# A change to a kernel

A Trainium2 kernel in raw Bass. Each change is traced through the code before it is run; then its result is given, and at the end why.

## The kernel

This version passes the check below. Parts that the changes do not touch are left out, as marked.

~~~python
from contextlib import ExitStack
import concourse.bass as bass
from concourse import mybir
F32 = mybir.dt.float32
BF16 = mybir.dt.bfloat16
I32 = mybir.dt.int32
U32 = mybir.dt.uint32
ALU = mybir.AluOpType
ACT = mybir.ActivationFunctionType
AX_X = mybir.AxisListType.X
P = 128
BANK = 512
class Engine:
    def __init__(self, name, sem):
        self.name, self.sem, self.count, self.queue, self.reached = name, sem, 0, [], {}
    def wait(self, *tokens):
        for token in tokens:
            if token is None:
                continue
            if isinstance(token, list):
                self.wait(*token)
                continue
            sem, value, key = token
            if self.reached.get(key, 0) < value:
                self.reached[key] = value
                self.queue.append(lambda e, s=sem, v=value: e.wait_ge(s, v))
    def quiet(self, instruction, *tokens):
        self.wait(*tokens)
        self.queue.append(instruction)
    def do(self, instruction, *tokens):
        self.wait(*tokens)
        self.count += 1
        self.queue.append(lambda e: instruction(e).then_inc(self.sem, 1))
        return (self.sem, self.count, self.name)
# ... lines 35 to 37 left out
        for instruction in self.queue:
            instruction(e)
class Lane:
    def __init__(self, name, sem):
        self.name, self.sem, self.count = name, sem, 0
    def send(self, engine, instruction, *tokens):
        engine.wait(*tokens)
        self.count += 16
        engine.queue.append(lambda e: instruction(e).then_inc(self.sem, 16))
        return (self.sem, self.count, self.name)
    def last(self):
        return (self.sem, self.count, self.name) if self.count else None
class Ring:
    def __init__(self, buffers):
        self.buffers, self.free = buffers, [[] for _ in buffers]
    def __getitem__(self, i):
        return self.buffers[i % len(self.buffers)]
    def idle(self, i):
        return self.free[i % len(self.buffers)]
    def used(self, i, *tokens):
        self.free[i % len(self.buffers)] = list(tokens)
class Core:
    def __init__(self, nc, ctx):
        self.nc, self.ctx, self.lanes, self.names = nc, ctx, {}, {}
        self.pe, self.act, self.dve, self.pool, self.sp = (
            Engine(n, ctx.enter_context(nc.semaphore("done_" + n))) for n in ("pe", "act", "dve", "pool", "sp"))
        self.engines = [self.pe, self.act, self.dve, self.pool, self.sp]
        self.banks = Ring([ctx.enter_context(nc.psum_tensor(f"bank{i}", [P, BANK], F32)) for i in range(8)])
    def lane(self, name):
        if name not in self.lanes:
            self.lanes[name] = Lane(name, self.ctx.enter_context(self.nc.semaphore("dma_" + name)))
        return self.lanes[name]
    def tile(self, ctx, name, shape, dt=F32):
        self.names[name] = self.names.get(name, 0) + 1
        if self.names[name] > 1:
            name = f"{name}_v{self.names[name]}"
        return ctx.enter_context(self.nc.sbuf_tensor(name, shape, dt))
    def ring(self, ctx, name, n, shape, dt=F32):
        return Ring([self.tile(ctx, f"{name}{i}", shape, dt) for i in range(n)])
    def everyone_waits_for_everyone(self):
        ends = [e.last() for e in self.engines] + [lane.last() for lane in self.lanes.values()]
        for e in self.engines:
            e.wait(*[t for t in ends if t is not None])
def pipeline(count, schedule):
    for step in range(count + max(lag for _, lag in schedule)):
        for stage, lag in schedule:
            if 0 <= step - lag < count:
                stage(step - lag)
def inverse_root(core, scratch, variance, eps, *tokens):
    dve = core.dve
    v, half, t, y = (scratch[:, i, :] for i in range(4))
# ... lines 89 to 92 left out
    for _ in range(3):
# ... lines 94 to 97 left out
def statistics(core, stats, moments, source, n, eps, scratch, *tokens):
    dve = core.dve
    for i in range(n):
        a = dve.do(lambda e, i=i: e.bn_stats(stats[:, i, :], source(i)), *(tokens if i == 0 else ()))
    for i in range(n):
        a = dve.do(lambda e, i=i: e.bn_aggr(moments[:, i, :], stats[:, i, :]), a)
    return inverse_root(core, scratch, moments[:, 0:n, 1], eps, a)
def transpose_into(core, bank, columns, source, ident, wait, rows=P):
    for i in range(columns):
        core.pe.wait(*wait)
        wait = ()
        step = (lambda e, i=i: e.transpose(bank[:, i * rows:(i + 1) * rows], source(i), ident[0:rows, 0:rows]))
        token = core.pe.do(step) if i == columns - 1 else core.pe.quiet(step)
    return token
def build(nc, A, out, debug=None):
    B, S, D = A["L0_attn_x"].shape
# ... lines 114 to 117 left out
    KD, KF = D // P, F // P
    NM = 6 * D
    HEADS, KW = A["L1_attn_stt_energy"].shape[1], A["L1_attn_stt_energy"].shape[3]
    assert D == 2 * P and S == 1024 and CAP == 1024 and E == 16
    ctx = ExitStack()
    with ctx:
        core = Core(nc, ctx)
        pe, act, dve, pool, sp = core.engines
        banks = core.banks
        x1_dram = nc.dram_tensor("x_after_retention", [T, D], F32, kind="Internal").ap()
        xn_dram = nc.dram_tensor("moe_input", [T, D], F32, kind="Internal").ap()
        logit_dram = nc.dram_tensor("router_logits", [E, T], F32, kind="Internal").ap()
        moe_dram = nc.dram_tensor("moe_output", [T, D], F32, kind="Internal").ap()
        gate_dram = nc.dram_tensor("gates", [T, E], F32, kind="Internal").ap()
        row0_dram = nc.dram_tensor("rows_layer0", [B, 4 * D], F32, kind="Internal").ap()
        row1_dram = nc.dram_tensor("rows_layer1", [B, 5 * D], F32, kind="Internal").ap()
        TILE_T = 96
        NT = -(-S // TILE_T)
        BAND_SIZE = 1568 * P
        assert BAND_SIZE >= (TILE_T + 1) * (P + 1) * HEADS
        band_dram = [nc.dram_tensor(f"bands{i}", [NT, BAND_SIZE], F32, kind="Internal").ap() for i in range(2)]
        ident = core.tile(ctx, "ident", [P, P])
        cols = core.tile(ctx, "mod_columns", [P, 12, B])
        zero = core.tile(ctx, "zero", [P, BAND_SIZE // P])
# ... lines 142 to 146 left out
        SHIFT0, SCALE0, SHIFT1A, SCALE1A, SHIFT1B, SCALE1B = range(0, 12, 2)
        with ExitStack() as part:
# ... lines 149 to 191 left out
            dve.wait(a, got)
# ... lines 193 to 229 left out
def retention(core, A, g):
    pe, act, dve, pool, sp = core.engines
    banks, ident, cols = core.banks, g["ident"], g["cols"]
    B, S, D, T, F, E, KD, KF = (g[n] for n in ("B", "S", "D", "T", "F", "E", "KD", "KF"))
    GT = BANK
    C = GT // P
# ... lines 236 to 238 left out
    x1_dram = g["x1_dram"].rearrange("(n c p) d -> n p c d", c=C, p=P)
    xn_dram = g["xn_dram"].rearrange("(n c p) d -> n p c d", c=C, p=P)
    with ExitStack() as part:
        def tile(name, shape, dt=F32):
            return core.tile(part, name, shape, dt)
        def ring(name, n, shape):
            return core.ring(part, name, n, shape)
        w_ret, w1, w2 = tile("w_ret", [P, KD, D]), tile("w1", [P, KD, F]), tile("w2", [P, KF, D])
        w_router = tile("w_router", [P, KD, E])
        ret_bias, ln1_scale, ln1_bias, b1 = (tile(n, [P, k]) for n, k in (("ret_bias", KD), ("ln1_scale", KD), ("ln1_bias", KD), ("b1", KF)))
        router_bias = tile("router_bias", [E, 1])
        b2_row, nw_row = tile("b2_row", [P, D]), tile("nw_row", [P, D])
        half = tile("half", [P, GT])
        x, rows = ring("x", 6, [P, C, D]), ring("rows", 2, [P, 4, D])
        xh, h1T, th, q, r = ring("xh", 1, [P, C, D]), ring("h1T", 2, [P, KD, GT]), ring("th", 1, [P, KD, GT]), ring("q", 2, [P, KD, GT]), ring("r", 2, [P, KD, GT])
        xh2, hT, act_T = ring("xh2", 1, [P, C, D]), ring("hT", 2, [P, KD, GT]), ring("gT", 2, [P, KF, GT])
        v, x1, h2, xn, xnT = (ring(n, k, [P, C, D]) for n, k in (("v", 2), ("x1_", 2), ("h2_", 2), ("xn", 2), ("xnT", 1)))
        square = tile("square", [P, D])
        lg = ring("lg", 2, [E, GT])
        stats, moments = tile("stats", [P, C, 6]), tile("moments", [P, C, 2])
        scratch = tile("scratch", [P, 4, C])
        sumsq = ring("sumsq", 2, [P, C])
        lane = core.lane("weights")
# ... lines 262 to 273 left out
        got_x, got_rows, done = {}, {}, {}
        def load(i):
            got_x[i] = core.lane(f"x{i % 6}").send(sp, lambda e: e.dma_start(x[i][:, :, :], x_dram[i]), x.idle(i))
            zl = core.lane("zeros")
            zl.send(sp, lambda e: e.dma_start(g["moe_dram"].rearrange("(n p c) d -> n p (c d)", p=P, c=C)[i],
                                              g["zero"][:, 0:C * D]), g["zero_ready"])
            if i < 2 * g["NT"]:
                size = g["BAND_SIZE"] // P
                zl.send(sp, lambda e: e.dma_start(g["band_dram"][i % 2][i // 2].rearrange("(p c) -> p c", p=P), g["zero"][:, 0:size]))
# ... lines 283 to 287 left out
        def norm_in(i):
            y, a = statistics(core, stats, moments, lambda c: x[i][:, c, :], C, 1e-5, scratch, got_x[i])
            dve.wait(a, xh.idle(i))
            for c in range(C):
                a = dve.do(lambda e, c=c: e.tensor_scalar(xh[i][:, c, :], x[i][:, c, :], moments[:, c, 0:1], y[:, c:c + 1],
                                                          ALU.subtract, ALU.mult))
            done["xh", i] = a
        def pair(n):
            return (0, 1) if n % 2 == 0 else (2, 3)
        uses = [0]
# ... lines 298 to 300 left out
        def to_features(i, source, ready, write):
            for k, u in enumerate(next_pair()):
                t = transpose_into(core, banks[u], C, lambda c, k=k: source[:, c, k * P:(k + 1) * P], ident, [ready, banks.idle(u)])
                banks.used(u, write(k, banks[u], t))
            return t
        def modulate(i):
            b = i // PER
            def write(k, bank, t):
                a = act.do(lambda e: e.activation(h1T[i][:, k, :], bank[:, :], ACT.Identity,
                                                  scale=cols[:, g["SCALE0"] + k, b:b + 1], bias=cols[:, g["SHIFT0"] + k, b:b + 1]), t, h1T.idle(i))
# ... lines 311 to 333 left out
        def norm_mid(i):
# ... lines 335 to 344 left out
            dve.wait(a, xh2.idle(i))
# ... lines 346 to 350 left out
        def affine_mid(i):
            def write(k, bank, t):
                a = act.do(lambda e: e.activation(hT[i][:, k, :], bank[:, :], ACT.Identity,
                                                  scale=ln1_scale[:, k:k + 1], bias=ln1_bias[:, k:k + 1]), t, hT.idle(i))
# ... lines 355 to 357 left out
        def expand(i, fs):
            for f in fs:
                u = 4 + f % 2
                for k in range(KD):
                    step = (lambda e, f=f, k=k, u=u: e.matmul(banks[u][:, :], w1[:, k, f * P:(f + 1) * P], hT[i][:, k, :],
                                                              start=k == 0, stop=k == KD - 1))
                    m = pe.do(step, done["hT", i], banks.idle(u))
                a = act.do(lambda e, f=f, u=u: e.activation(act_T[i][:, f, :], banks[u][:, :], ACT.Gelu_apprx_tanh, bias=b1[:, f:f + 1]),
                           m, act_T.idle(i))
                banks.used(u, a)
            done["gT", i] = a
        def contract(i, c):
# ... lines 370 to 394 left out
        def residual(i):
# ... lines 396 to 400 left out
            dve.wait(h2.idle(i))
# ... lines 402 to 415 left out
        def rms_norm(i):
            y, a = inverse_root(core, scratch, sumsq[i][:, :], 1e-5, done["sumsq", i])
            dve.wait(xn.idle(i))
# ... lines 419 to 431 left out
        def route(i):
            u, _ = next_pair()
# ... lines 434 to 449 left out
def find_threshold(core, part, L, block_ones, ready):
    pe, act, dve, pool, sp = core.engines
# ... lines 452 to 454 left out
    bank = core.banks[0]
# ... lines 456 to 473 left out
def experts(core, A, g):
    pe, act, dve, pool, sp = core.engines
    banks, ident = core.banks, g["ident"]
    D, T, F, E, KD, KF, CAP = (g[n] for n in ("D", "T", "F", "E", "KD", "KF", "CAP"))
    G = P // E
    W = T // G
    CH = W // P
    NONE = 4096
    PER_BANK = BANK // P
    HT = CAP // 2
    C = HT // P
    NI = 2 * E
    with ExitStack() as part:
        def tile(name, shape, dt=F32):
            return core.tile(part, name, shape, dt)
        def ring(name, n, shape, dt=F32):
            return core.ring(part, name, n, shape, dt)
# ... lines 491 to 493 left out
        b1 = tile("fc1_bias", [P, E, KF])
# ... lines 495 to 500 left out
        xgT, hidden = ring("xgT", 2, [P, KD, HT]), ring("hidden", 2, [P, KF, HT])
        w1, w2, b2_row = ring("fc1", 2, [P, KD, F]), ring("fc2", 2, [P, KF, D]), ring("fc2_bias", 2, [P, D])
        y, ys = ring("y", 2, [P, D]), ring("ys", 2, [P, C, D])
        PC = 2
# ... lines 505 to 508 left out
        lane = core.lane("routing_in")
        for dst, src in ((L[:, :], g["logit_dram"].rearrange("e (g t) -> (e g) t", g=G)),
# ... lines 511 to 513 left out
            ready = lane.send(sp, lambda e, dst=dst, src=src: e.dma_start(dst, src))
        done = {}
        def load_weights(e_):
            lane = core.lane(f"expert_w{e_ % 2}")
# ... lines 518 to 529 left out
        dve.wait(a)
# ... lines 531 to 562 left out
        def make_gates():
            probs, kept = f2, f1
            view = lambda x: x[:, :].rearrange("p (c e g) -> p c e g", e=E, g=G)
            over_e = lambda x: x[:, :].rearrange("p (c e g) -> p c g e", e=E, g=G)
            row = gate_row
            bc = lambda x: x[:, :, :].unsqueeze(2).to_broadcast([P, CH, E, G])
# ... lines 569 to 592 left out
        def mark(i, piece):
            x, n = i // 2, i * PIECES + piece
            c0 = (i % 2) * CH // 2 + piece * PC
            cs = slice(c0, c0 + PC)
# ... lines 597 to 607 left out
        def listing(i, piece):
# ... lines 609 to 611 left out
            for c in range(PC):
                for gr in range(G):
                    end = c == PC - 1 and gr == G - 1
                    step = (lambda e, c=c, gr=gr, first=opening and c == 0 and gr == 0, final=closing and end: e.matmul(
# ... lines 616 to 627 left out
        def fetch(i):
# ... lines 629 to 631 left out
            pool.wait(done["idx", x], xg.idle(i))
# ... lines 633 to 639 left out
        def fetch_gates(i):
            x, h = i // 2, i % 2
            pool.wait(done["gates"], gg.idle(i))
# ... lines 643 to 646 left out
        def turn(i):
# ... lines 648 to 653 left out
        def expand(i, fs):
            x = i // 2
            for f in fs:
                u = 4 + f % 2
                for k in range(KD):
                    m = pe.do(lambda e, f=f, k=k, u=u: e.matmul(banks[u][:, :], w1[x][:, k, f * P:(f + 1) * P], xgT[i][:, k, :],
                                                                start=k == 0, stop=k == KD - 1), done["xgT", i], done["w", x], banks.idle(u))
                a = act.do(lambda e, f=f, u=u: e.activation(hidden[i][:, f, :], banks[u][:, :], ACT.Gelu, bias=b1[:, x, f:f + 1]), m, hidden.idle(i))
                banks.used(u, a)
            xgT.used(i, m)
            done["hidden", i] = a
        def contract(i, c):
            x, h = i // 2, i % 2
            u = 6 + c % 2
            for f in range(KF):
                step = (lambda e, f=f: e.matmul(banks[u][:, 0:D], hidden[i][:, f, c * P:(c + 1) * P], w2[x][:, f, :], start=f == 0, stop=f == KF - 1))
# ... lines 670 to 682 left out
        def scatter(i):
            x, h = i // 2, i % 2
            pool.wait(done["ys", i], done.get(("sc", 2 * x - 1)), done.get(("sc", 2 * x - 2)))
# ... lines 686 to 692 left out
        pipeline(NI, [
            (next_weights, 5), (fetch, 2), (fetch_gates, 3), (lambda i: mark(i, 0), 0), (turn, 3), (lambda i: contract(i, 0), 5), (lambda i: mark(i, 1), 0),
            (lambda i: contract(i, 1), 5), (lambda i: listing(i, 0), 0), (lambda i: mark(i, 2), 0), (lambda i: contract(i, 2), 5),
            (lambda i: expand(i, (0, 1)), 4), (lambda i: mark(i, 3), 0), (lambda i: listing(i, 1), 0), (lambda i: contract(i, 3), 5),
            (scatter, 5), (lambda i: expand(i, (2, 3)), 4), (lambda i: listing(i, 2), 0),
            (lambda i: expand(i, tuple(range(4, KF))), 4), (lambda i: listing(i, 3), 0),
        ])
        core.everyone_waits_for_everyone()
def layer_one(core, A, g):
    pe, act, dve, pool, sp = core.engines
    banks, ident, cols = core.banks, g["ident"], g["cols"]
    B, S, D, T, KD, H, KW, TT, NT = (g[n] for n in ("B", "S", "D", "T", "KD", "HEADS", "KW", "TILE_T", "NT"))
    F = A["L1_ffn_W1"].shape[1]
    KF = F // P
    C = S // P
    HC = C // 2
    HD = D // H
    PAD = P - TT
    HJ = P // HD
    BC = 4
    x1_dram = g["x1_dram"].rearrange("(b c p) d -> b p c d", c=C, p=P)
    moe_dram = g["moe_dram"].rearrange("(b c p) d -> b p c d", c=C, p=P)
    out_dram = g["out"].rearrange("b (c p) d -> b c p d", p=P)
    with ExitStack() as part:
        def tile(name, shape, dt=F32):
            return core.tile(part, name, shape, dt)
        def ring(name, n, shape):
            return core.ring(part, name, n, shape)
        w_fc, w1, w2 = tile("w_fc", [P, KD, D]), tile("l1_w1", [P, KD, F]), tile("l1_w2", [P, KF, D])
# ... lines 722 to 738 stand in the diff
                 (w1[:, :, :], A["L1_ffn_W1"].rearrange("(k p) n -> p k n", p=P)),
                 (w2[:, :, :], A["L1_ffn_W2"].rearrange("(k p) n -> p k n", p=P)),
                 (pe_bias[:, :, :].rearrange("p a k -> p (a k)"), A["L1_attn_b_pe"].rearrange("(a d) -> a d", a=1).to_broadcast([P, 2 * KW])),
                 (energy[:, :, :].rearrange("p h k -> p (h k)"), A["L1_attn_stt_energy"].rearrange("a h b k -> (a b) (h k)").to_broadcast([P, H * KW])),
                 (b1[:, :], A["L1_ffn_b1_c"]), (per_count[:, :], A["per_count"].to_broadcast([P, S]))]
        loads += [(w_pe[j * HD:(j + 1) * HD, :, j, :], A["L1_attn_W_pe"].rearrange("d (a k) -> d a k", a=2)) for j in range(HJ)]
        for dst, src in loads:
            weights = lane.send(sp, lambda e, dst=dst, src=src: e.dma_start(dst, src), a)
        for i in range(2):
# ... lines 748 to 809 stand in the diff
            a = dve.do(lambda e: e.tensor_tensor(w[n][:, :, :].rearrange("p k h -> p h k"), e1[n][:, :, :],
                                                 total[n][:, :].unsqueeze(2).to_broadcast([P, H, KW]), ALU.mult), a, w.idle(n))
            e1.used(n, a)
            row = (P + 1) * H
            t = c * P
            while t < (c + 1) * P:
                i, tt = t // TT, t % TT
                rows = min(TT - tt, (c + 1) * P - t)
                off = tt * row + (PAD - KW + 1) * H
                dst = g["band_dram"][b % 2][i:i + 1, off:off + rows * row].rearrange("a (n r) -> (a n) r", r=row)[:, 0:KW * H]
                src = w[n][t - c * P:t - c * P + rows, :, :].rearrange("p k h -> p (k h)")
                sent = core.lane(f"w{n % 2}").send(sp, lambda e, dst=dst, src=src: e.dma_start(dst, src), a, done.get(("band", b - 2, i)))
# ... lines 822 to 890 stand in the diff
        def load_rows(b):
            done["row_mid", b] = core.lane("row_mid").send(sp, lambda e: e.dma_start(
                row_mid[b][:, :, :].rearrange("p a d -> p (a d)"), g["row1_dram"][b:b + 1, D:3 * D].to_broadcast([P, 2 * D])), row_mid.idle(b))
        def load_out_rows(b):
# ... lines 895 to 995 stand in the diff
def kernel(**inputs):
    import numpy as np
    import concourse.bacc as bacc
    from concourse.bass_utils import run_bass_kernel_spmd
    x = {name: np.asarray(a) for name, a in inputs.items()}
    B, S, D = x["L0_attn_x"].shape
    E = x["L0_ffn_router_weight"].shape[0]
    keep = ["L0_attn_x", "L0_attn_W_ret", "L0_attn_W1", "L0_attn_W2", "L0_attn_b2", "L0_attn_ln2_scale", "L0_attn_ln2_bias",
            "L0_ffn_norm_weight", "L0_ffn_router_bias", "L0_ffn_router_weight", "L0_ffn_fc2_bias", "L0_wmod", "L1_wmod",
            "L1_attn_W_pe", "L1_attn_b_pe", "L1_attn_stt_energy", "L1_attn_gamma", "L1_attn_beta", "L1_ffn_W1", "L1_ffn_W2", "L1_ffn_b2"]
    arrays = {n: x[n] for n in keep}
    arrays["L0_cT"], arrays["L1_cT"] = x["L0_c"].T, x["L1_c"].T
    arrays["L0_ffn_router_wT"] = x["L0_ffn_router_weight"].T
    arrays["L0_ffn_fc1_wT"] = x["L0_ffn_fc1_weight"].transpose(0, 2, 1)
    arrays["L0_ffn_fc2_wT"] = x["L0_ffn_fc2_weight"].transpose(0, 2, 1)
    arrays["L1_attn_W_fcT"] = x["L1_attn_W_fc"].T
    for n in ("L0_attn_b_ret", "L0_attn_ln1_scale", "L0_attn_ln1_bias", "L0_attn_b1", "L0_ffn_fc1_bias", "L1_ffn_b1"):
        arrays[n + "_c"] = columns(x[n])
    p = np.arange(P)
    G = P // E
# ... lines 1016 to 1020 left out
    c, gr = np.divmod(np.arange(P), G)
    arrays["chunk_ids"] = np.tile((gr * (B * S // G // P) + c).astype(np.float32), (P, 1))
# ... lines 1023 to 1025 left out
    for name, a in arrays.items():
        a = np.ascontiguousarray(a)
        feed[f"in_{name}"] = a
        A[name] = nc.dram_tensor(f"in_{name}", a.shape, mybir.dt.from_np(a.dtype), kind="ExternalInput").ap()
# ... lines 1030 to 1033 left out
~~~

## The check

Each version is built for the chip and then run in the instruction-level simulator with its race detector on. The run must end, and the outputs must be finite and agree with the reference within bounds. A version can fail by a data race, a semaphore race, a deadlock, NaN or inf, wrong values, a read of memory that it has not written, or a refusal by the build. The simulator fills memory that was never written with NaN and refuses most reads of bytes that still belong to an earlier tile.

## Change 1, to the kernel above

~~~diff
--- before.py
+++ after.py
@@ -722,17 +722,22 @@
         w_pe = tile("w_pe", [P, 2, HJ, KW])
         pe_bias, energy = tile("pe_bias", [P, 2, KW]), tile("energy", [P, H, KW])
         b1, per_count = tile("l1_b1", [P, KF]), tile("per_count", [P, S])
-        x2, moe, xh, v = ring("x2_", 3, [P, C, D]), ring("moe", 1, [P, C, D]), ring("l1_xh", 1, [P, C, D]), ring("l1_v", 1, [P, C, D])
+        x2, moe, xh, v = (ring(n, k, [P, HC, D]) for n, k in (("x2_", 6), ("moe", 2), ("l1_xh", 2), ("l1_v", 2)))
+        h4T, hidden = ring("h4T", 2, [P, KD, BANK]), ring("l1_hidden", 1, [P, KF, BANK])
         row_in, row_mid, row_out = ring("row_in", 1, [P, D]), ring("row_mid", 1, [P, 2, D]), ring("row_out", 1, [P, 2, D])
         h3T, avgT = ring("h3T", 2, [P, KD, S]), ring("avgT", 2, [P, KD, PAD + S + PAD])
-        convT, h4T, hidden = ring("convT", 1, [P, KD, S]), ring("h4T", 2, [P, KD, S]), ring("l1_hidden", 1, [P, KF, BANK])
-        pc, gate, w = ring("pc", 1, [P, 2, H, KW]), ring("gate", 1, [P, H, KW]), ring("w", 2, [P, KW, H])
-        e1 = ring("e1", 2, [P, H, KW])
+        convT = ring("convT", 1, [P, KD, S])
+        pc, e1, w = ring("pc", 2, [P, 2, H, KW]), ring("e1", 3, [P, H, KW]), ring("w", 2, [P, KW, H])
         top, total = ring("top", 2, [P, H]), ring("total", 2, [P, H])
         band, bandT = ring("band", 2, [TT, P, H]), ring("bandT", 2, [P, H, TT])
         window, conv = ring("window", 2, [P, D]), ring("conv", 2, [TT, D])
         o = ring("o", 2, [P, D])
-        stats, moments, scratch = tile("l1_stats", [P, C, 6]), tile("l1_moments", [P, C, 2]), tile("l1_scratch", [P, 4, C])
+        stats, moments, scratch = tile("l1_stats", [P, HC, 6]), tile("l1_moments", [P, HC, 2]), tile("l1_scratch", [P, 4, HC])
+        small_bank, expand_bank, contract_bank = (Ring([banks[u] for u in us]) for us in ((0, 1, 2, 3), (4, 5), (6, 7)))
+        uses = [0]
+        def take():
+            uses[0] += 1
+            return uses[0]
         a = pool.do(lambda e: e.memset(w_pe[:, :, :, :], 0.0))
         lane = core.lane("l1_weights")
         loads = [(w_fc[:, :, :], A["L1_attn_W_fcT"].rearrange("(k p) n -> p k n", p=P)),
@@ -748,62 +753,73 @@
             pool.quiet(lambda e, i=i: e.memset(avgT[i][:, :, 0:PAD], 0.0))
             pads_ready = pool.do(lambda e, i=i: e.memset(avgT[i][:, :, PAD + S:], 0.0))
         done = {}
-        def load(b):
-            done["x1", b] = core.lane(f"l1_x{b % 3}").send(sp, lambda e: e.dma_start(x2[b][:, :, :], x1_dram[b]), x2.idle(b))
-            lane = core.lane("l1_moe")
-            lane.send(sp, lambda e: e.dma_start(moe[b][:, :, :], moe_dram[b]), moe.idle(b))
-            done["moe", b] = lane.send(sp, lambda e: e.dma_start(row_in[b][:, :], g["row1_dram"][b:b + 1, 0:D].to_broadcast([P, D])), row_in.idle(b))
-        def norm_in(b):
-            bc = row_in[b][:, :].unsqueeze(1).to_broadcast([P, C, D])
-            a = pool.do(lambda e: e.tensor_tensor(moe[b][:, :, :], moe[b][:, :, :], bc, ALU.mult), done["moe", b])
-            row_in.used(b, a)
-            a = dve.do(lambda e: e.tensor_tensor(x2[b][:, :, :], x2[b][:, :, :], moe[b][:, :, :], ALU.add), a, done["x1", b])
-            moe.used(b, a)
-            y, a = statistics(core, stats, moments, lambda c: x2[b][:, c, :], C, 1e-5, scratch, a)
-            dve.wait(xh.idle(b))
-            for c in range(C):
-                a = dve.do(lambda e, c=c: e.tensor_scalar(xh[b][:, c, :], x2[b][:, c, :], moments[:, c, 0:1], y[:, c:c + 1], ALU.subtract, ALU.mult), a)
-            done["xh", b] = a
+        def load(b, half):
+            n = 2 * b + half
+            cs = slice(half * HC, (half + 1) * HC)
+            if half == 0:
+                done["row_in", b] = core.lane("row_in").send(sp, lambda e: e.dma_start(
+                    row_in[b][:, :], g["row1_dram"][b:b + 1, 0:D].to_broadcast([P, D])), row_in.idle(b))
+            done["x1", n] = core.lane(f"l1_x{n % 6}").send(sp, lambda e: e.dma_start(x2[n][:, :, :], x1_dram[b][:, cs, :]), x2.idle(n))
+            done["moe", n] = core.lane(f"l1_moe{n % 2}").send(sp, lambda e: e.dma_start(moe[n][:, :, :], moe_dram[b][:, cs, :]), moe.idle(n))
+        def join(b, half):
+            n = 2 * b + half
+            bc = row_in[b][:, :].unsqueeze(1).to_broadcast([P, HC, D])
+            done["gained", n] = pool.do(lambda e: e.tensor_tensor(moe[n][:, :, :], moe[n][:, :, :], bc, ALU.mult), done["moe", n], done["row_in", b])
+            if half == 1:
+                row_in.used(b, done["gained", n])
+        def norm_in(b, half):
+            n = 2 * b + half
+            a = dve.do(lambda e: e.tensor_tensor(x2[n][:, :, :], x2[n][:, :, :], moe[n][:, :, :], ALU.add), done["gained", n], done["x1", n])
+            moe.used(n, a)
+            y, a = statistics(core, stats, moments, lambda c: x2[n][:, c, :], HC, 1e-5, scratch, a)
+            dve.wait(xh.idle(n))
+            for c in range(HC):
+                a = dve.do(lambda e, c=c: e.tensor_scalar(xh[n][:, c, :], x2[n][:, c, :], moments[:, c, 0:1], y[:, c:c + 1], ALU.subtract, ALU.mult), a)
+            done["xh", n] = a
+        def to_features(b, half, source, ready, target, scale, shift, free):
+            for k in range(KD):
+                u = take()
+                t = transpose_into(core, small_bank[u], HC, lambda c, k=k: source[:, c, k * P:(k + 1) * P], ident, [ready, small_bank.idle(u)])
+                a = act.do(lambda e, k=k, u=u: e.activation(target(k), small_bank[u][:, :], ACT.Identity, scale=cols[:, g[scale] + k, b:b + 1],
+                                                            bias=cols[:, g[shift] + k, b:b + 1]), t, free)
+                small_bank.used(u, a)
+            return t, a
         def turn_in(b, half):
-            for k in range(KD):
-                u = k
-                t = transpose_into(core, banks[u], HC, lambda c, k=k: xh[b][:, half * HC + c, k * P:(k + 1) * P], ident, [done["xh", b], banks.idle(u)])
-                a = act.do(lambda e, k=k, u=u: e.activation(h3T[b][:, k, half * BANK:(half + 1) * BANK], banks[u][:, :], ACT.Identity,
-                                                            scale=cols[:, g["SCALE1A"] + k, b:b + 1], bias=cols[:, g["SHIFT1A"] + k, b:b + 1]), t, h3T.idle(b))
-                banks.used(u, a)
-            if half == 1:
-                xh.used(b, t)
+            n = 2 * b + half
+            t, a = to_features(b, half, xh[n], done["xh", n], lambda k: h3T[b][:, k, half * BANK:(half + 1) * BANK], "SCALE1A", "SHIFT1A", h3T.idle(b))
+            xh.used(n, t)
             done["h3T", b] = a
-        def average(b):
-            for k in range(KD):
-                view = avgT[b][:, k, PAD:PAD + S]
-                a = dve.do(lambda e, k=k, view=view: e.tensor_tensor_scan(view, h3T[b][:, k, :], g["zero"][:, 0:S], 0.0, ALU.add, ALU.add),
-                           done["h3T", b], avgT.idle(b), weights)
-                a = dve.do(lambda e, view=view: e.tensor_tensor(view, view, per_count[:, :], ALU.mult), a)
-            done["avgT", b] = a
-        def kernels_a(b, c):
+        def average(b, k):
+            view = avgT[b][:, k, PAD:PAD + S]
+            a = dve.do(lambda e: e.tensor_tensor_scan(view, h3T[b][:, k, :], g["zero"][:, 0:S], 0.0, ALU.add, ALU.add),
+                       done["h3T", b], avgT.idle(b), weights)
+            done["avgT", b] = dve.do(lambda e: e.tensor_tensor(view, view, per_count[:, :], ALU.mult), a)
+        def kernel_product(b, c, j):
+            n, u = b * C + c, take()
+            m = pe.do(lambda e: e.matmul(small_bank[u][:, 0:2 * HJ * KW], avgT[b][:, j, PAD + c * P:PAD + (c + 1) * P],
+                                         w_pe[:, :, :, :].rearrange("p a j k -> p (a j k)"), start=True, stop=True),
+                      done["avgT", b], weights, small_bank.idle(u))
+            a = dve.do(lambda e: e.tensor_tensor(
+                pc[n][:, :, j * HJ:(j + 1) * HJ, :], small_bank[u][:, 0:2 * HJ * KW].rearrange("p (a j k) -> p a j k", a=2, j=HJ),
+                pe_bias[:, :, :].unsqueeze(2).to_broadcast([P, 2, HJ, KW]), ALU.add), m, pc.idle(n))
+            small_bank.used(u, a)
+            if j == KD - 1:
+                done["gate", n] = act.do(lambda e: e.activation(pc[n][:, 1, :, :], pc[n][:, 1, :, :], ACT.Tanh, scale=0.5), a)
+        def energies(b, c):
             n = b * C + c
-            for j in range(KD):
-                u = j
-                m = pe.do(lambda e, j=j, u=u: e.matmul(banks[u][:, 0:2 * HJ * KW], avgT[b][:, j, PAD + c * P:PAD + (c + 1) * P],
-                                                       w_pe[:, :, :, :].rearrange("p a j k -> p (a j k)"), start=True, stop=True),
-                          done["avgT", b], weights, banks.idle(u))
-                a = dve.do(lambda e, j=j, u=u: e.tensor_tensor(
-                    pc[n][:, :, j * HJ:(j + 1) * HJ, :], banks[u][:, 0:2 * HJ * KW].rearrange("p (a j k) -> p a j k", a=2, j=HJ),
-                    pe_bias[:, :, :].unsqueeze(2).to_broadcast([P, 2, HJ, KW]), ALU.add), m, pc.idle(n))
-                banks.used(u, a)
-            a = act.do(lambda e: e.activation(gate[n][:, :, :], pc[n][:, 1, :, :], ACT.Tanh, scale=0.5), a, gate.idle(n))
-            a = dve.do(lambda e: e.scalar_tensor_tensor(out=e1[n][:, :, :], in0=gate[n][:, :, :], scalar=1.0, in1=pc[n][:, 0, :, :],
-                                                        op0=ALU.add, op1=ALU.mult), a, e1.idle(n))
+            a = dve.do(lambda e: e.scalar_tensor_tensor(out=e1[n][:, :, :], in0=pc[n][:, 1, :, :], scalar=1.0, in1=pc[n][:, 0, :, :],
+                                                        op0=ALU.add, op1=ALU.mult), done["gate", n], e1.idle(n))
             pc.used(n, a)
-            gate.used(n, a)
             a = dve.do(lambda e: e.scalar_tensor_tensor(out=e1[n][:, :, :], in0=e1[n][:, :, :], scalar=0.5, in1=energy[:, :, :],
                                                         op0=ALU.mult, op1=ALU.add), a)
             a = dve.do(lambda e: e.tensor_reduce(top[n][:, :], e1[n][:, :, :], AX_X, ALU.max), a, top.idle(n))
             a = pool.do(lambda e: e.tensor_tensor(e1[n][:, :, :], e1[n][:, :, :], top[n][:, :].unsqueeze(2).to_broadcast([P, H, KW]), ALU.subtract), a)
             top.used(n, a)
-            done["exp", n] = act.do(lambda e: e.activation(e1[n][:, :, :], e1[n][:, :, :], ACT.Exp), a)
-        def kernels_b(b, c):
+            done["energy", n] = a
+        def exponentials(b, c):
+            n = b * C + c
+            done["exp", n] = act.do(lambda e: e.activation(e1[n][:, :, :], e1[n][:, :, :], ACT.Exp), done["energy", n])
+        def softmax(b, c):
             n = b * C + c
             a = dve.do(lambda e: e.tensor_reduce(total[n][:, :], e1[n][:, :, :], AX_X, ALU.add), done["exp", n])
             a = dve.do(lambda e: e.reciprocal(total[n][:, :], total[n][:, :]), a)
@@ -822,69 +838,78 @@
                 t += rows
             w.used(n, sent)
             done["w", b, c] = sent
-        def load_band(b, i):
-            n = b * NT + i
+        def load_band(n):
+            b, i = divmod(n, NT)
+            if b == B:
+                return
             chunks = range(i * TT // P, min(C - 1, (i * TT + TT - 1) // P) + 1)
             done["band", b, i] = core.lane(f"band{n % 2}").send(sp, lambda e: e.dma_start(
                 band[n][:, :, :].rearrange("t s h -> t (s h)"), g["band_dram"][b % 2][i:i + 1, 0:TT * P * H].rearrange("a (t r) -> (a t) r", t=TT)),
                 band.idle(n), *[done["w", b, c] for c in chunks])
-        def band_turn(b, i):
+        def band_turn(b, i, qs):
             n = b * NT + i
-            for q in range(H // BC):
-                u = q % 2
+            for q in qs:
+                u = take()
                 for j in range(BC):
                     h = q * BC + j
-                    t = pe.do(lambda e, h=h, j=j, u=u: e.transpose(banks[u][:, j * TT:(j + 1) * TT], band[n][:, :, h], ident[0:TT, 0:TT]),
-                              done["band", b, i], banks.idle(u))
-                if q % 2 == 0:
-                    a = act.do(lambda e, q=q, u=u: e.copy(bandT[n][:, q * BC:(q + 1) * BC, :].rearrange("p h t -> p (h t)"), banks[u][:, 0:BC * TT]),
-                               t, bandT.idle(n))
-                    done["bandT0", n] = a
-                else:
-                    a = dve.do(lambda e, q=q, u=u: e.tensor_copy(bandT[n][:, q * BC:(q + 1) * BC, :].rearrange("p h t -> p (h t)"), banks[u][:, 0:BC * TT]),
-                               t, bandT.idle(n))
-                    done["bandT1", n] = a
-                banks.used(u, a)
-            band.used(n, t)
+                    step = lambda e, h=h, j=j, u=u: e.transpose(small_bank[u][:, j * TT:(j + 1) * TT], band[n][:, :, h], ident[0:TT, 0:TT])
+                    if j < BC - 1:
+                        pe.quiet(step, done["band", b, i], small_bank.idle(u))
+                    else:
+                        t = pe.do(step)
+                a = act.do(lambda e, q=q, u=u: e.copy(bandT[n][:, q * BC:(q + 1) * BC, :].rearrange("p h t -> p (h t)"), small_bank[u][:, 0:BC * TT]),
+                           t, bandT.idle(n))
+                small_bank.used(u, a)
+            done["bandT", n] = a
+            if qs[-1] == H // BC - 1:
+                band.used(n, t)
+                load_band(n + 2)
+        def window_turn(b, i):
+            n, u = b * NT + i, take()
             for k in range(KD):
-                t = pe.do(lambda e, k=k: e.transpose(banks[2][:, k * P:(k + 1) * P], avgT[b][:, k, i * TT:i * TT + P], ident[:, :]),
-                          banks.idle(2), pads_ready)
+                t = pe.do(lambda e, k=k: e.transpose(small_bank[u][:, k * P:(k + 1) * P], avgT[b][:, k, i * TT:i * TT + P], ident[:, :]),
+                          small_bank.idle(u), pads_ready)
             if i == NT - 1:
                 avgT.used(b, t)
-            a = act.do(lambda e: e.copy(window[n][:, :], banks[2][:, 0:D]), t, window.idle(n))
-            banks.used(2, a)
+            a = act.do(lambda e: e.copy(window[n][:, :], small_bank[u][:, 0:D]), t, window.idle(n))
+            small_bank.used(u, a)
             done["window", n] = a
         def band_product(b, i):
-            n = b * NT + i
+            n, u = b * NT + i, take()
             for h in range(H):
-                m = pe.do(lambda e, h=h: e.matmul(banks[3][0:TT, h * HD:(h + 1) * HD], bandT[n][:, h, :], window[n][:, h * HD:(h + 1) * HD],
-                                                  start=True, stop=True), done["bandT0", n], done["bandT1", n], done["window", n], banks.idle(3))
+                step = lambda e, h=h: e.matmul(small_bank[u][0:TT, h * HD:(h + 1) * HD], bandT[n][:, h, :], window[n][:, h * HD:(h + 1) * HD],
+                                               start=True, stop=True)
+                if h < H - 1:
+                    pe.quiet(step, done["bandT", n], done["window", n], small_bank.idle(u))
+                else:
+                    m = pe.do(step)
             bandT.used(n, m)
             window.used(n, m)
-            a = dve.do(lambda e: e.tensor_copy(conv[n][:, :], banks[3][0:TT, 0:D]), m, conv.idle(n))
-            banks.used(3, a)
+            a = dve.do(lambda e: e.tensor_copy(conv[n][:, :], small_bank[u][0:TT, 0:D]), m, conv.idle(n))
+            small_bank.used(u, a)
             done["conv", n] = a
         def conv_turn(b, i):
-            n = b * NT + i
+            n, u = b * NT + i, take()
             size = min(TT, S - i * TT)
             for k in range(KD):
-                t = pe.do(lambda e, k=k: e.transpose(banks[2][:, k * TT:(k + 1) * TT], conv[n][:, k * P:(k + 1) * P], ident[0:TT, 0:TT]),
-                          done["conv", n], banks.idle(2))
+                t = pe.do(lambda e, k=k: e.transpose(small_bank[u][:, k * TT:(k + 1) * TT], conv[n][:, k * P:(k + 1) * P], ident[0:TT, 0:TT]),
+                          done["conv", n], small_bank.idle(u))
             conv.used(n, t)
             a = act.do(lambda e: e.copy(convT[b][:, :, i * TT:i * TT + size],
-                                        banks[2][:, 0:KD * TT].rearrange("p (k t) -> p k t", k=KD)[:, :, 0:size]), t, convT.idle(b))
-            banks.used(2, a)
+                                        small_bank[u][:, 0:KD * TT].rearrange("p (k t) -> p k t", k=KD)[:, :, 0:size]), t, convT.idle(b))
+            small_bank.used(u, a)
             done["convT", b] = a
         def mix(b, c):
+            n, u = 2 * b + c // HC, take()
             for k in range(KD):
-                pe.quiet(lambda e, k=k: e.matmul(banks[3][:, 0:D], convT[b][:, k, c * P:(c + 1) * P], w_fc[:, k, :], start=k == 0, stop=False),
-                         done["convT", b], banks.idle(3))
+                pe.quiet(lambda e, k=k: e.matmul(small_bank[u][:, 0:D], convT[b][:, k, c * P:(c + 1) * P], w_fc[:, k, :], start=k == 0, stop=False),
+                         done["convT", b], small_bank.idle(u))
             for k in range(KD):
-                m = pe.do(lambda e, k=k: e.matmul(banks[3][:, k * P:(k + 1) * P], h3T[b][:, k, c * P:(c + 1) * P], ident[:, :],
+                m = pe.do(lambda e, k=k: e.matmul(small_bank[u][:, k * P:(k + 1) * P], h3T[b][:, k, c * P:(c + 1) * P], ident[:, :],
                                                   start=False, stop=k == KD - 1))
-            a = act.do(lambda e: e.copy(v[b][:, c, :], banks[3][:, 0:D]), m, v.idle(b))
-            banks.used(3, a)
-            done["v", b, c // HC] = a
+            a = act.do(lambda e: e.copy(v[n][:, c % HC, :], small_bank[u][:, 0:D]), m, v.idle(n))
+            small_bank.used(u, a)
+            done["v", n] = a
             if c == C - 1:
                 convT.used(b, m)
                 h3T.used(b, m)
@@ -895,101 +920,110 @@
             done["row_out", b] = core.lane("row_out").send(sp, lambda e: e.dma_start(
                 row_out[b][:, :, :].rearrange("p a d -> p (a d)"), g["row1_dram"][b:b + 1, 3 * D:5 * D].to_broadcast([P, 2 * D])), row_out.idle(b))
         def norm_mid_a(b, half):
-            cs = slice(half * HC, (half + 1) * HC)
-            y, a = statistics(core, stats, moments, lambda c: v[b][:, half * HC + c, :], HC, 1e-6, scratch[:, :, 0:HC], done["v", b, half])
+            n = 2 * b + half
+            y, a = statistics(core, stats, moments, lambda c: v[n][:, c, :], HC, 1e-6, scratch, done["v", n])
             for c in range(HC):
-                a = dve.do(lambda e, c=c: e.tensor_scalar(v[b][:, half * HC + c, :], v[b][:, half * HC + c, :], moments[:, c, 0:1],
-                                                          y[:, c:c + 1], ALU.subtract, ALU.mult), a)
+                a = dve.do(lambda e, c=c: e.tensor_scalar(v[n][:, c, :], v[n][:, c, :], moments[:, c, 0:1], y[:, c:c + 1], ALU.subtract, ALU.mult), a)
             bc = lambda r: row_mid[b][:, r:r + 1, :].to_broadcast([P, HC, D])
-            pool.do(lambda e: e.tensor_tensor(x2[b][:, cs, :], x2[b][:, cs, :], bc(1), ALU.add), done["row_mid", b], done["xh", b])
-            a = pool.do(lambda e: e.tensor_tensor(v[b][:, cs, :], v[b][:, cs, :], bc(0), ALU.mult), a)
+            pool.do(lambda e: e.tensor_tensor(x2[n][:, :, :], x2[n][:, :, :], bc(1), ALU.add), done["row_mid", b], done["xh", n])
+            a = pool.do(lambda e: e.tensor_tensor(v[n][:, :, :], v[n][:, :, :], bc(0), ALU.mult), a)
             if half == 1:
                 row_mid.used(b, a)
-            done["mid", b, half] = a
+            done["mid", n] = a
         def norm_mid_b(b, half):
-            cs = slice(half * HC, (half + 1) * HC)
-            a = dve.do(lambda e: e.tensor_tensor(x2[b][:, cs, :], x2[b][:, cs, :], v[b][:, cs, :], ALU.add), done["mid", b, half])
-            y, a = statistics(core, stats, moments, lambda c: x2[b][:, half * HC + c, :], HC, 1e-5, scratch[:, :, 0:HC], a)
+            n = 2 * b + half
+            a = dve.do(lambda e: e.tensor_tensor(x2[n][:, :, :], x2[n][:, :, :], v[n][:, :, :], ALU.add), done["mid", n])
+            y, a = statistics(core, stats, moments, lambda c: x2[n][:, c, :], HC, 1e-5, scratch, a)
             for c in range(HC):
-                a = dve.do(lambda e, c=c: e.tensor_scalar(v[b][:, half * HC + c, :], x2[b][:, half * HC + c, :], moments[:, c, 0:1],
-                                                          y[:, c:c + 1], ALU.subtract, ALU.mult), a)
-            done["h4", b, half] = a
+                a = dve.do(lambda e, c=c: e.tensor_scalar(v[n][:, c, :], x2[n][:, c, :], moments[:, c, 0:1], y[:, c:c + 1], ALU.subtract, ALU.mult), a)
+            done["h4", n] = a
         def turn_mid(b, half):
+            n = 2 * b + half
+            t, a = to_features(b, half, v[n], done["h4", n], lambda k: h4T[n][:, k, :], "SCALE1B", "SHIFT1B", h4T.idle(n))
+            v.used(n, t)
+            done["h4T", n] = a
+        def expand(b, half, f):
+            n, u = 2 * b + half, f
             for k in range(KD):
-                u = k
-                t = transpose_into(core, banks[u], HC, lambda c, k=k: v[b][:, half * HC + c, k * P:(k + 1) * P], ident, [done["h4", b, half], banks.idle(u)])
-                a = act.do(lambda e, k=k, u=u: e.activation(h4T[b][:, k, half * BANK:(half + 1) * BANK], banks[u][:, :], ACT.Identity,
-                                                            scale=cols[:, g["SCALE1B"] + k, b:b + 1], bias=cols[:, g["SHIFT1B"] + k, b:b + 1]), t, h4T.idle(b))
-                banks.used(u, a)
-            if half == 1:
-                v.used(b, t)
-            done["h4T", b, half] = a
-        def expand(b, half, f):
+                m = pe.do(lambda e, k=k: e.matmul(expand_bank[u][:, :], w1[:, k, f * P:(f + 1) * P], h4T[n][:, k, :],
+                                                  start=k == 0, stop=k == KD - 1), done["h4T", n], expand_bank.idle(u))
+            a = act.do(lambda e: e.activation(hidden[n][:, f, :], expand_bank[u][:, :], ACT.Relu, bias=b1[:, f:f + 1]), m, hidden.idle(n))
+            expand_bank.used(u, a)
+            done["hidden", n] = a
+            if f == KF - 1:
+                h4T.used(n, m)
+        def row_gain(b, half):
             n = 2 * b + half
-            u = 4 + f % 2
-            for k in range(KD):
-                m = pe.do(lambda e, k=k: e.matmul(banks[u][:, :], w1[:, k, f * P:(f + 1) * P], h4T[b][:, k, half * BANK:(half + 1) * BANK],
-                                                  start=k == 0, stop=k == KD - 1), done["h4T", b, half], banks.idle(u))
-            a = act.do(lambda e: e.activation(hidden[n][:, f, :], banks[u][:, :], ACT.Relu, bias=b1[:, f:f + 1]), m, hidden.idle(n))
-            banks.used(u, a)
-            done["hidden", n] = a
-            if half == 1 and f == KF - 1:
-                h4T.used(b, m)
-        def row_gain(b):
-            bc = row_out[b][:, 1:2, :].to_broadcast([P, C, D])
-            done["x3", b] = pool.do(lambda e: e.tensor_tensor(x2[b][:, :, :], x2[b][:, :, :], bc, ALU.add), done["row_out", b], done["h4", b, 1])
+            bc = row_out[b][:, 1:2, :].to_broadcast([P, HC, D])
+            done["x3", n] = pool.do(lambda e: e.tensor_tensor(x2[n][:, :, :], x2[n][:, :, :], bc, ALU.add), done["row_out", b], done["h4", n])
         def contract(b, half, c):
-            n, at = 2 * b + half, half * HC + c
-            u = 6 + c % 2
+            n, u = 2 * b + half, c
             for f in range(KF):
-                step = (lambda e, f=f: e.matmul(banks[u][:, 0:D], hidden[n][:, f, c * P:(c + 1) * P], w2[:, f, :], start=f == 0, stop=f == KF - 1))
+                step = (lambda e, f=f: e.matmul(contract_bank[u][:, 0:D], hidden[n][:, f, c * P:(c + 1) * P], w2[:, f, :], start=f == 0, stop=f == KF - 1))
                 if f == KF - 1:
                     m = pe.do(step)
                 else:
-                    pe.quiet(step, done["hidden", n], banks.idle(u))
+                    pe.quiet(step, done["hidden", n], contract_bank.idle(u))
             if c == HC - 1:
                 hidden.used(n, m)
-            a = dve.do(lambda e: e.tensor_tensor(o[c][:, :], banks[u][:, 0:D], row_out[b][:, 0, :], ALU.mult), m, done["row_out", b], o.idle(c))
-            banks.used(u, a)
-            a = dve.do(lambda e: e.tensor_tensor(o[c][:, :], o[c][:, :], x2[b][:, at, :], ALU.add), a, done["x3", b])
-            o.used(c, core.lane(f"out{c % 2}").send(sp, lambda e: e.dma_start(out_dram[b, at], o[c][:, :]), a))
-            if half == 1 and c == HC - 1:
-                x2.used(b, a)
-                row_out.used(b, a)
-        mlp = [lambda b: row_gain(b)]
+            a = dve.do(lambda e: e.tensor_tensor(o[c][:, :], contract_bank[u][:, 0:D], row_out[b][:, 0, :], ALU.mult), m, done["row_out", b], o.idle(c))
+            contract_bank.used(u, a)
+            a = dve.do(lambda e: e.tensor_tensor(o[c][:, :], o[c][:, :], x2[n][:, c, :], ALU.add), a, done["x3", n])
+            o.used(c, core.lane(f"out{c % 2}").send(sp, lambda e: e.dma_start(out_dram[b, half * HC + c], o[c][:, :]), a))
+            if c == HC - 1:
+                x2.used(n, a)
+                if half == 1:
+                    row_out.used(b, a)
+        plan = []
+        def at(place, lag, stage, *args):
+            plan.append((place, len(plan), lambda b: stage(b, *args), lag))
+        at(0.0, 3, load_out_rows)
+        at(2.0, 2, load_rows)
+        at(7.9, 0, load, 0)
+        at(14.0, 0, load, 1)
+        at(9.5, 0, join, 0)
+        at(11.4, 0, norm_in, 0)
+        at(0.0, 1, join, 1)
+        at(0.1, 1, turn_in, 0)
+        at(0.35, 1, norm_in, 1)
+        at(1.05, 1, turn_in, 1)
+        at(1.3, 1, average, 0)
+        at(1.5, 1, average, 1)
+        for c in range(C):
+            start = 2.2 + 1.2 * c
+            for j in range(KD):
+                at(start + 0.4 * j, 1, kernel_product, c, j)
+            at(start + 0.9, 1, energies, c)
+            at(start + 1.3, 1, exponentials, c)
+            at(start + 1.7, 1, softmax, c)
+        at(6.0, 1, lambda b: [load_band(n) for n in range(2)] if b == 0 else None)
+        mixed = 0
+        for i in range(NT):
+            at(i + 0.1, 2, band_turn, i, (0, 1))
+            at(i + 0.4, 2, window_turn, i)
+            at(i + 0.6, 2, band_turn, i, (2, 3))
+            at(i + 1.2, 2, band_product, i)
+            at(i + 1.7, 2, conv_turn, i)
+            while mixed < C and (mixed + 1) * P <= (i + 1) * TT:
+                at(i + 2.05, 2, mix, mixed)
+                mixed += 1
+        while mixed < C:
+            at(NT + 1.3, 2, mix, mixed)
+            mixed += 1
+        at(7.4, 2, norm_mid_a, 0)
+        at(8.4, 2, norm_mid_b, 0)
+        at(9.7, 2, turn_mid, 0)
+        at(0.2, 3, norm_mid_a, 1)
+        at(1.4, 3, norm_mid_b, 1)
+        at(2.6, 3, turn_mid, 1)
+        at(0.9, 3, row_gain, 0)
+        at(2.7, 3, row_gain, 1)
         for half in range(2):
-            mlp += [lambda b, half=half, f=f: expand(b, half, f) for f in range(KF)]
-            mlp += [lambda b, half=half, c=c: contract(b, half, c) for c in range(HC)]
-        conv_units = []
-        for i in range(NT + 2):
-            def unit(b, i=i):
-                if i + 1 < NT:
-                    load_band(b, i + 1)
-                if i < NT:
-                    band_turn(b, i)
-                if 1 <= i <= NT:
-                    band_product(b, i - 1)
-                if i >= 2:
-                    conv_turn(b, i - 2)
-            conv_units.append(unit)
-        mix_units = [lambda b, half=half, c=c: mix(b, half * HC + c) for half in range(2) for c in range(HC)]
-        mid_units = mix_units + [lambda b: norm_mid_a(b, 0), lambda b: norm_mid_a(b, 1), lambda b: norm_mid_b(b, 0),
-                                 lambda b: norm_mid_b(b, 1), lambda b: turn_mid(b, 0), lambda b: turn_mid(b, 1)]
-        in_units = [load, norm_in, lambda b: turn_in(b, 0), lambda b: turn_in(b, 1), average]
-        for c in range(C + 1):
-            def unit(b, c=c):
-                if c < C:
-                    kernels_a(b, c)
-                if c >= 1:
-                    kernels_b(b, c - 1)
-            in_units.append(unit)
-        first = [(load_rows, 1), (load_out_rows, 2), (lambda b: load_band(b, 0), 1)]
-        side = [(u, 1) for u in conv_units] + [(u, 1) for u in mid_units]
-        ins = [(u, 0) for u in in_units]
-        spread = []
-        total_units = [(k / len(x), u) for x in (side, ins, [(u, 2) for u in mlp]) for k, u in enumerate(x)]
-        spread = [u for _, u in sorted(total_units, key=lambda z: z[0])]
-        pipeline(B, first + spread)
+            for f in range(KF):
+                at(6.4 * half + 0.4 * f + 0.25, 3, expand, half, f)
+            for c in range(HC):
+                at(6.4 * half + 3.45 + 0.8 * c, 3, contract, half, c)
+        pipeline(B, [(stage, lag) for _, _, stage, lag in sorted(plan, key=lambda z: z[:2])])
         core.everyone_waits_for_everyone()
 def columns(vector):
     return vector.reshape(-1, P).T
~~~

### Trace

1. The diff, hunk by hunk.
- Hunk 1: `x2` (6 slots), `moe`, `xh`, `v` (2 each) become `[P, HC, D]` halves. `h4T` is halved, `pc` gets 2 slots, `e1` 3, `gate` goes. New rings: `small_bank` (banks 0-3, picked by `take()`), `expand_bank` (4, 5), `contract_bank` (6, 7).
- Hunk 2: `load`, `join`, `norm_in` per half; new lanes `row_in`, `l1_x3..5`, `l1_moe0..1`; Tanh in place in `pc`; the kernel stage is split.
- Hunk 3: `load_band(n)` is chained from `band_turn`; `window_turn` is split off; `pe.quiet` on inner steps.
- Hunk 4: stages indexed by `n = 2*b + half`; a schedule of (place, lag).

2. Constants. `C = 8`, `HC = 4`, `KD = 2`, `NT = 11`, `PAD = 32`. The assert gives `97*129*H <= 200704`, so H is at most 16. The old `band_product` needs both `bandT0` and `bandT1`, so `H // BC` is at least 2. H and KF are not printed. The plan's groups 0..3 fit H = 16, and its places fit KF = 8 (last expand at 3.05, first contract at 3.45).

3. Can waits form a cycle? Every wait takes a token that an earlier Python call returned, and each queue is filled in that same order. No cycle can form. What remains is a missing `done` key or an `idle` read before the matching `used`. Batch b runs in step b + lag.

4. Input halves. Step b: `load(b,0)` 7.9, `join` 9.5, `norm_in` 11.4, `load(b,1)` 14.0. Step b+1: `join(b,1)` 0.0, `turn_in(b,0)` 0.1, `norm_in(b,1)` 0.35, `turn_in(b,1)` 1.05. All keys exist in time.
- `row_in`, one slot: `used` at 0.0 precedes the next load at 7.9.
- `x2`: is slot 0 reloaded too early? n = 0 and n = 6 share it. `x2.used(0, a)` is set in `contract(0,0,3)` at 5.85 of step 3, and `load(3,0)` comes at 7.9. For half 1 the places are 12.25 and 14.0. `x2.idle(n)` holds the right token both times.
- Each `x2` and `moe` slot has its own lane, as the Trainium skill, "DMA: Bandwidth & Descriptors", asks: one semaphore per buffer in flight.
- `xh[2b+2]` is written at 11.4, after `xh.used(2b)` at 0.1.

5. Banks. `take()` returns 1, 2, 3, 4, giving banks 1, 2, 3, 0. Each stage waits on `small_bank.idle(u)` before its first PE write and calls `small_bank.used(u, a)` with the single reader before the next `take()`. No bank stays open across stages. The old `banks.free` tokens are dropped, but the printed `everyone_waits_for_everyone()` ends `experts`. Late binding: loops pass `u=u` as a default, `transpose_into` receives `small_bank[u]` eagerly, and elsewhere `u` is fixed per call.

6. The `quiet` steps. In `band_turn`, j = 0..2 carry the waits and j = 3 carries the increment; `band_product` does the same over h. The Trainium skill, "TensorE: Matmul & The Clock Gate", states that matmuls complete in program order, so an increment on the last one is sound. In `mix`, `start=k == 0` opens the group and no other matmul enters that bank before the identity products, so the accumulation is intact.

7. Kernel weights. c = 0: products 2.2 and 2.6, `energies` 3.1, `exponentials` 3.5, `softmax` 3.9. c = 7: 10.6 to 12.3.
- `done["avgT", b]` is the k = 1 token from 1.5, later on DVE than k = 0.
- In-place Tanh waits on the j = 1 add, which follows j = 0 in the DVE count. `energies` waits on `done["gate", n]`, and `pc.used` at 3.1 precedes the product of c = 2 at 4.6.
- `total[n]` has no `idle`: could it be overwritten under the multiply of n-2? The `energies` chain in between waits on later DVE tokens, which covers that read.
- `pe_bias` and `energy` are read on DVE, which waited on `weights` in `average`.

8. Band loads, the place most open to a missing key. For b = 0, place 6.0 of step 1 loads tiles 0 and 1, needing chunks 0 and 1 (rows 96..191), finished at 3.9 and 5.1. In step 2, `band_turn(0,0,(2,3))` at 0.6 calls `band.used` and then `load_band(2)`, which lands in slot 0 behind `band.idle`. At i = 9, `load_band(11)` is (1, 0) at 9.6; at i = 10, (1, 1) at 10.6. `done["w", 1, 0]` and `done["w", 1, 1]` date from 3.9 and 5.1 of the same step. For the last batch `divmod` gives `b == B` and returns. Rewrites of `band_dram[b % 2]` in step b+1 wait on `("band", b-2, i)`, all issued by 8.6 of step b. Waits on older `w` lane values are unambiguous, since later sends on that lane follow `w.idle(n)`.

9. Convolution rings. `bandT` and `window` of tile i are written from i+0.1 and i+0.4; `band_product(i-2)` released them at i-0.8. `conv` is written at i+1.2, released at i-0.3. `window_turn` has no `avgT` token, but PE already waited on it in `kernel_product`. The last window ends at 960+128 = 1088 = `PAD + S + PAD`. `avgT.used` at 10.4 precedes `average(b+2)` in the next step.

10. `mix` places: c = 0..7 at 3.05, 4.05, 5.05, 7.05, 8.05, 9.05, 11.05, 12.05. For c = 3, columns up to 512 need tile 5, turned at 6.7; c = 7 needs tile 10, turned at 11.7. `convT.used` and `h3T.used` at 12.05 precede `conv_turn` (1.7) and `turn_in` (0.1) of the next step.

11. Middle and output.
- `v[2b]` is written from 3.05 and was released at 9.7 of the step before. `v[2b+1]` is written from 8.05, after `turn_mid(b-1,1)` at 2.6.
- `norm_mid_a(b,0)` at 7.4 follows mix 3. `row_mid` is released at 0.2 and reloaded at 2.0.
- `h4T[2b]` is written at 9.7, after its release at 3.05.
- `hidden`, one slot: released at 5.85, rewritten at 6.65; released at 12.25, rewritten at 0.25.
- `row_out` is released at 12.25 and reloaded at 0.0. `row_gain` at 0.9 and 2.7 has its `h4` token.
- `stats`, `moments`, `scratch` now have HC columns and every caller passes HC; all users sit in chained DVE ops.

12. Legality and space. GpSimd touches SBUF only, and each DVE op has at most one PSUM input. The `x2`, `moe`, `xh`, `v` totals are unchanged, and `h4T` drops 8 KiB against small growth in `pc` and `e1`. Five more semaphores are small against the 256 on the core, of which some are reserved.

13. Weighing. No printed line leaves a missing key, an early overwrite, an unordered bank access or a cycle. The riskiest new access is the cross-batch `load_band(n + 2)`, closed by `band.idle(n), *[done["w", b, c] for c in chunks]` with the places of step 8. The remaining doubt is the unprinted H and KF. The version is expected to pass.

Verdict before the run: it passes the check (chance of passing: 85 in 100).

### Result

The version passed the check.

## Why change 1 passed

A near version failed with a data race:

~~~text
PsumBankConflict: PSUM bank conflict (core 0): Activation READ(bank2) and the earlier PE WRITE(bank2) both use PSUM bank 2, partitions 0-31, and nothing orders them: the earlier instruction is PE instruction #7041 and engine Activation is only synchronized with PE instructions through #7031.
Prior Instruction I-8170 :  PE Matmult out=[dt.float32@bank2_set+352:[[512, 128], [1, 96]]] in=[dt.float32@ident_set:[[128, 96], [1, 96]], dt.float32@conv0_set+128:[[256, 96], [1, 128]]] start_tensor_calc=True stop_tensor_calc=True is_transpose=True tile_size=(128, 128) tile_position=(0, 0)  update:S[done_pe]++1
[cut]
~~~

From that version to this one (the hunks that bear on the fault; 4 others are left out):

~~~diff
--- before.py
+++ after.py
@@ -734,11 +734,9 @@
         o = ring("o", 2, [P, D])
         stats, moments, scratch = tile("l1_stats", [P, HC, 6]), tile("l1_moments", [P, HC, 2]), tile("l1_scratch", [P, 4, HC])
-        halves = lambda u: Ring([banks[u][:, 0:D], banks[u][:, D:2 * D]])
-        turn_bank, expand_bank, kernel_bank = Ring([banks[0], banks[1]]), Ring([banks[4], banks[5]]), Ring([banks[7]])
-        window_spot, product_spot, contract_spot = halves(2), halves(3), halves(6)
-        uses = {"turn": 0, "window": 0, "product": 0, "kernel": 0}
-        def take(name):
-            uses[name] += 1
-            return uses[name]
+        small_bank, expand_bank, contract_bank = (Ring([banks[u] for u in us]) for us in ((0, 1, 2, 3), (4, 5), (6, 7)))
+        uses = [0]
+        def take():
+            uses[0] += 1
+            return uses[0]
         a = pool.do(lambda e: e.memset(w_pe[:, :, :, :], 0.0))
         lane = core.lane("l1_weights")
@@ -868,48 +866,48 @@
                 load_band(n + 2)
         def window_turn(b, i):
-            n, u = b * NT + i, take("window")
+            n, u = b * NT + i, take()
             for k in range(KD):
-                t = pe.do(lambda e, k=k: e.transpose(window_spot[u][:, k * P:(k + 1) * P], avgT[b][:, k, i * TT:i * TT + P], ident[:, :]),
-                          window_spot.idle(u), pads_ready)
+                t = pe.do(lambda e, k=k: e.transpose(small_bank[u][:, k * P:(k + 1) * P], avgT[b][:, k, i * TT:i * TT + P], ident[:, :]),
+                          small_bank.idle(u), pads_ready)
             if i == NT - 1:
                 avgT.used(b, t)
-            a = act.do(lambda e: e.copy(window[n][:, :], window_spot[u]), t, window.idle(n))
-            window_spot.used(u, a)
+            a = act.do(lambda e: e.copy(window[n][:, :], small_bank[u][:, 0:D]), t, window.idle(n))
+            small_bank.used(u, a)
             done["window", n] = a
         def band_product(b, i):
-            n, u = b * NT + i, take("product")
+            n, u = b * NT + i, take()
             for h in range(H):
-                step = lambda e, h=h: e.matmul(product_spot[u][0:TT, h * HD:(h + 1) * HD], bandT[n][:, h, :], window[n][:, h * HD:(h + 1) * HD],
+                step = lambda e, h=h: e.matmul(small_bank[u][0:TT, h * HD:(h + 1) * HD], bandT[n][:, h, :], window[n][:, h * HD:(h + 1) * HD],
                                                start=True, stop=True)
                 if h < H - 1:
-                    pe.quiet(step, done["bandT", n], done["window", n], product_spot.idle(u))
+                    pe.quiet(step, done["bandT", n], done["window", n], small_bank.idle(u))
                 else:
                     m = pe.do(step)
             bandT.used(n, m)
             window.used(n, m)
-            a = dve.do(lambda e: e.tensor_copy(conv[n][:, :], product_spot[u][0:TT, :]), m, conv.idle(n))
-            product_spot.used(u, a)
+            a = dve.do(lambda e: e.tensor_copy(conv[n][:, :], small_bank[u][0:TT, 0:D]), m, conv.idle(n))
+            small_bank.used(u, a)
             done["conv", n] = a
         def conv_turn(b, i):
-            n, u = b * NT + i, take("window")
+            n, u = b * NT + i, take()
             size = min(TT, S - i * TT)
             for k in range(KD):
-                t = pe.do(lambda e, k=k: e.transpose(window_spot[u][:, k * TT:(k + 1) * TT], conv[n][:, k * P:(k + 1) * P], ident[0:TT, 0:TT]),
-                          done["conv", n], window_spot.idle(u))
+                t = pe.do(lambda e, k=k: e.transpose(small_bank[u][:, k * TT:(k + 1) * TT], conv[n][:, k * P:(k + 1) * P], ident[0:TT, 0:TT]),
+                          done["conv", n], small_bank.idle(u))
             conv.used(n, t)
             a = act.do(lambda e: e.copy(convT[b][:, :, i * TT:i * TT + size],
-                                        window_spot[u][:, 0:KD * TT].rearrange("p (k t) -> p k t", k=KD)[:, :, 0:size]), t, convT.idle(b))
-            window_spot.used(u, a)
+                                        small_bank[u][:, 0:KD * TT].rearrange("p (k t) -> p k t", k=KD)[:, :, 0:size]), t, convT.idle(b))
+            small_bank.used(u, a)
             done["convT", b] = a
         def mix(b, c):
-            n, u = 2 * b + c // HC, take("product")
+            n, u = 2 * b + c // HC, take()
             for k in range(KD):
-                pe.quiet(lambda e, k=k: e.matmul(product_spot[u], convT[b][:, k, c * P:(c + 1) * P], w_fc[:, k, :], start=k == 0, stop=False),
-                         done["convT", b], product_spot.idle(u))
+                pe.quiet(lambda e, k=k: e.matmul(small_bank[u][:, 0:D], convT[b][:, k, c * P:(c + 1) * P], w_fc[:, k, :], start=k == 0, stop=False),
+                         done["convT", b], small_bank.idle(u))
             for k in range(KD):
-                m = pe.do(lambda e, k=k: e.matmul(product_spot[u][:, k * P:(k + 1) * P], h3T[b][:, k, c * P:(c + 1) * P], ident[:, :],
+                m = pe.do(lambda e, k=k: e.matmul(small_bank[u][:, k * P:(k + 1) * P], h3T[b][:, k, c * P:(c + 1) * P], ident[:, :],
                                                   start=False, stop=k == KD - 1))
-            a = act.do(lambda e: e.copy(v[n][:, c % HC, :], product_spot[u]), m, v.idle(n))
-            product_spot.used(u, a)
+            a = act.do(lambda e: e.copy(v[n][:, c % HC, :], small_bank[u][:, 0:D]), m, v.idle(n))
+            small_bank.used(u, a)
             done["v", n] = a
             if c == C - 1:
~~~

The change could most easily have broken at the assignment of PSUM banks to the split stages. Here every ring slot is a whole bank: `small_bank, expand_bank, contract_bank = (Ring([banks[u] for u in us]) for us in ((0, 1, 2, 3), (4, 5), (6, 7)))`. So `small_bank.idle(u)` holds PE off the entire bank until the last reader has finished, and the token that the reader waits on (`t` or `m`) covers every PE write there.

The near version cut a bank in two: `halves = lambda u: Ring([banks[u][:, 0:D], banks[u][:, D:2 * D]])`, with `window_spot` on bank 2. Each half kept its own token. The message's prior instruction I-8170 reads `conv0_set+128` and writes `bank2_set+352`: D + TT = 256 + 96, the k = 1 transpose of `conv_turn` in the upper half. The Activation read is not named; it is likely `e.copy(window[n][:, :], window_spot[u])` on the lower half, which waited only on its own transposes (through #7031), not on #7041.

The rule comes from the Trainium skill, "PSUM — Partial Sum Buffer": two engines on one bank and quadrant collide even at different addresses, so the guard goes by bank. The message agrees with it. The kernel before the change also shared `banks[2]` between the window transposes (then inside `band_turn`) and `conv_turn`, protected by the single whole-bank token `banks.idle(2)`. Neither version was run on a chip.

The trace in hindsight. Step 5 decided it: every stage waits on `small_bank.idle(u)` and records its single reader before the next `take()`, over whole banks. The last step named `load_band(n + 2)` as the riskiest access, while the near version's failure lay in the bank rings. Steps 2 and 11 rested on unprinted H and KF, inferred as 16 and 8 from the plan's groups and places; the pass shows the real values fit the schedule, without printing them. Step 11's claim of chained DVE users of `scratch` rested on left-out lines of `inverse_root`. Step 12's space and semaphore estimate was not summed; the build's acceptance settles it.

To carry over. When a change re-divides PSUM among pipelined stages, check that each ring slot with its own idle token is a whole bank. Two column halves of one bank on the same partitions, tracked separately, leave a PE write and another engine's read unordered.
